# Two layers of conditioned mixture-of-experts with routed and shared experts

A Trainium2 kernel in raw Bass, and a series of changes to it. Each change is traced through the code, then its result is given.

The kernel runs two mixture-of-experts layers over T tokens in groups of `G` tiles of 128, with one instruction stream per engine and semaphores as the only ordering between them. In each layer the tensor engine transposes tokens and multiplies them, the vector engine builds routing slots, the scalar engine applies activations and PSUM copies, and the pool queue scatters the token rows in `disp` to `rows0` or `rows1` in DRAM. The sync queue loads inputs and weights, then streams the scattered rows back as expert blocks once the scatter semaphores have reached their counts. Expert gate/up weights are split into a rounded high part `w_guh` and a low part `w_gul`, and three matmuls into one PSUM bank combine them with the split tokens. Expert results are scattered to `back0` or `back1` and added to `acc`.

## The inputs

The reference program's inputs, by name, type and shape:

~~~text
x: float32 [128, 32, 128]
itok_B_0_15: int32 [128]
itok_B_0_8: int32 [128]
L0_cond_weights: float32 [16, 128, 128]
L0_cond_b: float32 [16, 128]
L0_ffn_w_router: float32 [16, 128]
L0_ffn_gate_up_proj: float32 [16, 128, 512]
L0_ffn_down_proj: float32 [16, 256, 128]
L0_ffn_w_gate: float32 [256, 128]
L0_ffn_w_up: float32 [256, 128]
L0_ffn_w_down: float32 [128, 256]
L1_cond_W1: float32 [10, 128, 32]
L1_cond_b1: float32 [10, 32]
L1_cond_W2: float32 [10, 32, 128]
L1_cond_b2: float32 [10, 128]
L1_cond_gamma: float32 [10, 128]
L1_cond_beta: float32 [10, 128]
L1_ffn_router_w: float32 [128, 8]
L1_ffn_w1: float32 [8, 128, 512]
L1_ffn_b1: float32 [8, 512]
L1_ffn_w2: float32 [8, 512, 128]
L1_ffn_b2: float32 [8, 128]
L1_ffn_sw1: float32 [128, 512]
L1_ffn_sb1: float32 [512]
L1_ffn_sw2: float32 [512, 128]
L1_ffn_sb2: float32 [128]
~~~

## The kernel

This version passes the check below. Parts that the changes do not touch are left out, as marked.

~~~python
import concourse.bass as bass
from concourse import mybir
from contextlib import ExitStack
def adaln_moe_two_layers(
    nc: bass.Bass,
    x: bass.AP,
    subj: bass.AP,
    lang: bass.AP,
    c0_w: bass.AP,
    c0_b: bass.AP,
    f0_router: bass.AP,
    f0_gate_up: bass.AP,
    f0_down: bass.AP,
    f0_sh_gate: bass.AP,
    f0_sh_up: bass.AP,
    f0_sh_down: bass.AP,
    c1_w1: bass.AP,
    c1_b1: bass.AP,
    c1_w2: bass.AP,
    c1_b2: bass.AP,
    c1_gamma: bass.AP,
    c1_beta: bass.AP,
# ... lines 23 to 32 left out
):
# ... lines 34 to 37 left out
    ALU = mybir.AluOpType
    ACT = mybir.ActivationFunctionType
    AX = mybir.AxisListType
    ds = bass.ds
    P = 128
    T, H = x.shape
    B = subj.shape[1]
    S = T // B
    NSUB = c0_w.shape[0]
# ... lines 47 to 49 left out
    NLANG = c1_b2.shape[0]
    A = c1_w1.shape[1] // NLANG
    E1, _, F1 = f1_w1.shape
    C1 = F1 // P
    TOP_K = 2
    CAP = min(max(4, -(-TOP_K * 5 * T // (4 * E1))), T)
    SHARED_SCALE = 0.1
    LN_EPS = 1e-5
    BIG = 2.0 ** 120
    TINY = 1.1920929e-07
    NT = T // P
    G = 4
    NG = NT // G
    GB = G * P // S
    GP = G * P
    QB = P // S
    NBLK = NT + E0 - 1
    NBLKP = -(-NBLK // 4) * 4
    U = 2
    UP = U * P
    GPE = CAP // UP
    NQ = E1 * GPE
    ROW = H + 1
    FAR = 65536
    DROP = 16384
    HID = NLANG * A
    NCH = -(-HID // P)
    TAIL = HID - (NCH - 1) * P
    LASTK = TAIL + NLANG
    KROWS = [P] * (NCH - 1) + [LASTK]
    assert CAP % UP == 0 and TAIL % 32 == 0 and NG % 2 == 0 and E1 % 2 == 0 and GPE % 2 == 1
    rows0 = nc.dram_tensor("rows0", (NBLKP * P, ROW), fp32).ap()
    back0 = nc.dram_tensor("back0", (T, H), fp32).ap()
    rows1 = nc.dram_tensor("rows1", (E1 * CAP, ROW), fp32).ap()
    back1 = nc.dram_tensor("back1", (TOP_K * T, H), fp32).ap()
# ... lines 85 to 91 left out
    with ctx:
        def sb(name, shape, dt=fp32):
            return ctx.enter_context(nc.sbuf_tensor(name, shape, dt))
        def sem(name):
            return ctx.enter_context(nc.semaphore(name))
        acc = sb("acc", [P, NT, H])
        featT = sb("featT", [P, T])
        disp = sb("disp", [P, NT, ROW])
        with ExitStack() as layer0:
            def sb0(name, shape, dt=fp32):
                return layer0.enter_context(nc.sbuf_tensor(name, shape, dt))
            c0w = sb0("c0w", [P, NSUB * H])
            w_dn = sb0("w_dn", [P, E0 * C0 * H])
            w_guh = sb0("w_guh", [P, E0 * F0x2], fp32r)
            w_gul = sb0("w_gul", [P, E0 * F0x2], fp32r)
        back = [[sb(f"back{k}_{g}", [P, G, H]) for g in range(NG)] for k in range(TOP_K)]
        y0g = [sb(f"y0g{k}", [P, G, H]) for k in range(4)]
        nrm = [sb(f"nrm{k}", [P, G, H]) for k in range(2)]
        w1r = [sb(f"w1r{k}", [P, F1]) for k in range(2)]
        w1h = [sb(f"w1h{k}", [P, F1], fp32r) for k in range(2)]
        w1l = [sb(f"w1l{k}", [P, F1], fp32r) for k in range(2)]
        w2r = [sb(f"w2r{k}", [P, C1, H]) for k in range(2)]
        NX = GPE
# ... lines 115 to 173 left out
        RT = NT // 4
        assert RT % G == 0
        W = NT * E0
# ... lines 177 to 210 left out
        PS = [ctx.enter_context(nc.psum_tensor(f"PS{i}", [P, 512], fp32)) for i in range(8)]
        x_ld = [sem(f"x_ld{g}") for g in range(NG)]
        ld_small = sem("ld_small")
        ld_c0w = sem("ld_c0w")
        ld_tab = sem("ld_tab")
        ld_sh0 = sem("ld_sh0")
        g_ld = [sem(f"g_ld{k}") for k in range(2)]
        g_hi = sem("g_hi")
        g_lo = sem("g_lo")
        e_xl = sem("e_xl")
        ld_dn = sem("ld_dn")
        ld_l1 = sem("ld_l1")
        zero0 = sem("zero0")
# ... lines 224 to 231 left out
        xT_done = sem("xT_done")
        pe_c = sem("pe_c")
        condA = sem("condA")
        condD = sem("condD")
# ... lines 236 to 242 left out
        sg0 = sem("sg0")
        mk0 = sem("mk0")
        pe_rank0 = sem("pe_rank0")
        slots0 = sem("slots0")
        blocks0 = sem("blocks0")
        scaled = sem("scaled")
        sc0 = [sem(f"sc0{k}") for k in range(2)]
        pe_gu = sem("pe_gu")
        sil_done = sem("sil_done")
        act_done = sem("act_done")
        pe_dn = sem("pe_dn")
        acc0 = sem("acc0")
        bx_ld = [sem(f"bx_ld{s}") for s in range(4)]
# ... lines 256 to 281 left out
        b_lg = sem("b_lg")
        b_lc = sem("b_lc")
        b_rk = sem("b_rk")
        b_bt = sem("b_bt")
        b_tk = sem("b_tk")
        ex_in = sem("ex_in")
        ex_out = sem("ex_out")
        mk1 = sem("mk1")
        pe_rank1 = sem("pe_rank1")
        slots1 = sem("slots1")
        codes0 = sem("codes0")
        codes1 = sem("codes1")
        sc1 = [[[sem(f"sc1_{k}{h}{b}") for b in range(2)] for h in range(2)] for k in range(2)]
        s_sp = sem("s_sp")
        s_gu = sem("s_gu")
        s_sl = sem("s_sl")
        s_dn = sem("s_dn")
        s_ac = sem("s_ac")
        gx_ld = [sem(f"gx_ld{k}") for k in range(NX)]
# ... lines 301 to 319 left out
        def at(ap, i):
            return ap[i] if isinstance(i, int) else ap[ds(i, 1)].squeeze(0)
        def residual(ops, eng, n):
            eng.wait_ge(y0_ld[n % 4], 16 * (n // 4 + 1))
            a = acc[:, n * G:(n + 1) * G, :]
            ops.tensor_tensor(a, a, y0g[n % 4][:, :, :], ALU.add).then_inc(x1_done, 1)
        def split_rounds(n):
            done = [min(m + max(m + 1 - NG // 2, 0), E0 // 2) if m > 0 else 0 for m in (n - 1, n)]
            return range(*done)
        assert split_rounds(NG - 1).stop == E0 // 2
        def tile(buf, i):
            return buf[:, i * P:(i + 1) * P]
        @block.sync
        def _(sp):
            sp.dma_start(acc[:, 0:G, :], x_g[0]).then_inc(x_ld[0], 16)
            sp.dma_start(w0off[:, :], subj).then_inc(ld_small, 16)
# ... lines 336 to 340 left out
                sp.dma_start(dst, src).then_inc(ld_tab, 16)
            for g in range(2, NG):
                sp.dma_start(acc[:, g * G:(g + 1) * G, :], x_g[g]).then_inc(x_ld[g], 16)
            sp.dma_start(shg[:, :], f0_sh_gate).then_inc(ld_sh0, 16)
            sp.dma_start(shu[:, :], f0_sh_up).then_inc(ld_sh0, 16)
            sp.dma_start(shd[:, :, :], f0_sh_down.rearrange("(c p) h -> p c h", p=P)).then_inc(ld_sh0, 16)
            sp.wait_ge(poolk, 3)
            zw = ROW * 4
            for r in range(0, NBLKP * P, P * 4):
                sp.dma_start(rows0[r:r + P * 4, :].rearrange("(p a) r -> p (a r)", p=P),
                             zrow[:, 0:zw]).then_inc(zero0, 16)
            sp.dma_start(w_dn[:, :].rearrange("p (e c h) -> p e c h", e=E0, c=C0),
                         f0_down.rearrange("e (c p) h -> p e c h", p=P)).then_inc(ld_dn, 16)
# ... lines 354 to 366 left out
            sp.dma_start(a_w2[TAIL:LASTK, c, :], c1_b2).then_inc(ld_l1, 16)
            sp.dma_start(a_b1[0:TAIL, c:c + 1], c1_b1[c * P:HID, :]).then_inc(ld_l1, 16)
            sp.dma_start(sw1[:, :], f1_sh_w1).then_inc(ld_l1, 16)
            sp.dma_start(sw2[:, :, :], f1_sh_w2.rearrange("(c p) h -> p c h", p=P)).then_inc(ld_l1, 16)
            sp.dma_start(sb1[:, :], f1_sh_b1).then_inc(ld_l1, 16)
            sp.dma_start(sb2[:, :], f1_sh_b2.partition_broadcast(P)).then_inc(ld_l1, 16)
            sp.wait_ge(pe_c, QB * NG)
            for r in range(E0 // 2):
                if r >= 2:
                    sp.wait_ge(g_lo, 2 * (r - 1))
                sp.dma_start(c0w[:, (r % 2) * 2 * F0x2:(r % 2 + 1) * 2 * F0x2].rearrange("p (e f) -> p e f", e=2),
                             f0_gate_up[2 * r:2 * r + 2].rearrange("e p f -> p e f")).then_inc(g_ld[r % 2], 16)
            def load_block(j, s, first=False):
                if not first:
                    sp.wait_ge(e_xt, j - 3)
                    sp.wait_ge(e_ix, j - 3)
                sp.dma_start(blk_x[s][:, :], at(rows0_b, j)).then_inc(bx_ld[s], 16)
            for k in range(2):
                sp.wait_ge(sc0[k], 16 * (NT // 2))
            for j in range(4):
                load_block(j, j, first=True)
            with sp.Fori(0, NBLKP // 4 - 1) as it:
                for s in range(4):
                    load_block(it * 4 + (4 + s), s)
            for s in range(4):
# ... lines 392 to 396 left out
            def load_weights(e, k, split=None):
                if split is not None:
                    sp.wait_ge(w_sp, split)
                sp.dma_start(w1r[k][:, :], at(f1_w1, e)).then_inc(w_ld[k], 16)
            def load_rest(e, k, free_at=None):
                if free_at is not None:
                    sp.wait_ge(q_oc, free_at)
                sp.dma_start(w2r[k][:, :, :], at(f1_w2, e).rearrange("(c p) h -> p c h", p=P)).then_inc(wb_ld[k], 16)
                sp.dma_start(b1r[k][:, :], at(f1_b1, e)).then_inc(wb_ld[k], 16)
                sp.dma_start(b2r[k][:, :], f1_b2[ds(e, 1), :].partition_broadcast(P)).then_inc(wb_ld[k], 16)
            def load_group(m, k, first=False):
                if not first:
                    sp.wait_ge(q_xt, m - (NX - 1))
                    sp.wait_ge(q_ix, m - (NX - 1))
                sp.dma_start(grp_x[k][:, :, :], at(rows1_q, m)).then_inc(gx_ld[k], 16)
            for e in range(2):
                load_weights(e, e)
                load_rest(e, e)
            for k in range(TOP_K):
                for h in range(2):
                    for b in range(2):
                        sp.wait_ge(sc1[k][h][b], 16 * (NT // 4))
            for m in range(NX):
                load_group(m, m, first=True)
            with sp.Fori(0, E1 // 2 - 1) as it:
                for u in range(2 * GPE):
                    load_group(it * (2 * GPE) + (NX + u), u % NX)
                    if u == 0:
# ... lines 425 to 442 left out
        def _(pool):
            gp = nc.gpsimd
            gp.memset(ident[:, :], 0.0).then_inc(poolk, 1)
            pool.wait_ge(poolk, 1)
            gp.affine_select(out=ident[:, :], in_=ident[:, :], compare_op=ALU.not_equal, fill=1.0,
                             base=0, pattern=[[-1, P]], channel_multiplier=1).then_inc(poolk, 1)
            gp.memset(zrow[:, :], 0.0).then_inc(poolk, 1)
            gp.memset(tri[:, :], -1.0).then_inc(poolk, 1)
            gp.memset(ones_b[:, :], 1.0).then_inc(poolk, 1)
            gp.memset(rst[:, :], 1.0).then_inc(poolk, 1)
            gp.memset(rst1[:, :], 1.0).then_inc(poolk, 1)
            pool.wait_ge(poolk, 7)
            gp.affine_select(out=tri[:, :], in_=tri[:, :], compare_op=ALU.is_ge, fill=0.0,
                             base=0, pattern=[[-1, P]], channel_multiplier=1).then_inc(poolk, 1)
            gp.memset(rst[:, :].rearrange("p (e i) -> p e i", i=NT)[:, :, 0:1], 0.0).then_inc(poolk, 1)
            gp.memset(rst1[:, :].rearrange("p (e i) -> p e i", i=RT)[:, :, 0:1], 0.0).then_inc(poolk, 1)
            gp.iota(rowI[:, :], pattern=[[1, 1]], base=0, channel_multiplier=1).then_inc(poolk, 1)
            gp.iota(codes[:, :], pattern=[[-P, NT]], base=FAR, channel_multiplier=-1,
                    allow_small_or_imprecise_dtypes=True).then_inc(poolk, 1)
            gp.iota(revE[:, :], pattern=[[-1, E0]], base=E0, channel_multiplier=0,
                    allow_small_or_imprecise_dtypes=True).then_inc(poolk, 1)
            gp.iota(baseE[:, :], pattern=[[CAP, E1]], base=-DROP, channel_multiplier=0,
                    allow_small_or_imprecise_dtypes=True).then_inc(poolk, 1)
            gp.iota(jrow[:, :], pattern=[[P, NBLKP]], base=0, channel_multiplier=0,
                    allow_small_or_imprecise_dtypes=True).then_inc(poolk, 1)
            gp.iota(colL[:, 0:HID], pattern=[[1, NLANG], [0, A]], base=0, channel_multiplier=0,
                    allow_small_or_imprecise_dtypes=True).then_inc(poolk, 1)
            gp.iota(colL[:, HID:NCH * P], pattern=[[1, NCH * P - HID]], base=0, channel_multiplier=0,
                    allow_small_or_imprecise_dtypes=True).then_inc(poolk, 1)
            gp.memset(ones_f[:, :], 1.0).then_inc(poolk, 1)
            gp.memset(epsc[:, :], LN_EPS).then_inc(poolk, 1)
            pool.wait_ge(poolk, 19)
            gp.tensor_copy(disp[:, :, H:ROW], codes[:, :].unsqueeze(2)).then_inc(codes0, 1)
            pool.wait_ge(zero0, 16 * (NBLKP // 4))
            pool.wait_ge(codes0, 1)
            for t in range(NT):
                if t % (NT // 2) == 0:
                    pool.wait_ge(slots0, t // (NT // 2) + 1)
                if t % G == 0:
                    pool.wait_ge(scaled, t + G)
                if t >= 2:
                    pool.wait_ge(sc0[t % 2], 16 * (t // 2))
                gp.indirect_dma_start(rows0, bass.IndirectOffsetOnAxis(ap=slot[:, 0, t:t + 1], axis=0),
                                      disp[:, t, :], None, bounds_check=NBLKP * P - 1,
                                      oob_is_err=False).then_inc(sc0[t % 2], 16)
            last_token = pool.to_reg(T - 1)
            with pool.Fori(0, NBLKP // 8) as it:
                for c in range(8):
                    s = c % 4
                    pool.wait_ge(e_oc, it * 8 + (c + 1))
                    pool.sem_inc(pool_turn)
                    gp.indirect_dma_start(back0, bass.IndirectOffsetOnAxis(ap=blk_i[c][:, 0:1], axis=0),
                                          blk_y[s][:, :], None, bounds_check=last_token,
                                          oob_is_err=False).then_inc(by_st[s], 16)
            pool.wait_ge(acc0, NG)
            pool.wait_ge(x1_done, 2)
            for n in range(2, NG):
                residual(gp, pool, n)
            pool.wait_ge(zero1, 16 * (E1 * CAP // (4 * P) + TOP_K * T // (8 * P)))
            HT = NT // 2
            for k in range(TOP_K):
                for t in range(NT):
                    if k == 0 and t % RT == 0:
                        pool.wait_ge(slots1, t // RT + 1)
                        pool.wait_ge(b_tk, (t + RT) // G)
                    if k == 1 and t == 0:
                        pool.wait_ge(slots1, NT // RT + 1)
                    h, i = t // HT, t % HT
                    if i >= 2:
                        pool.wait_ge(sc1[k][h][i % 2], 16 * (i // 2))
                    gp.indirect_dma_start(rows1, bass.IndirectOffsetOnAxis(ap=slot[:, k, t:t + 1], axis=0),
                                          disp[:, t, :], None, bounds_check=E1 * CAP - 1,
                                          oob_is_err=False).then_inc(sc1[k][h][i % 2], 16)
                    if (k, t) in ((0, NT - 8), (1, HT - 8)):
                        h = k
                        for b in range(2):
                            pool.wait_ge(sc1[0][h][b], 16 * (HT // 2))
                        half = slice(h * HT, (h + 1) * HT)
                        gp.tensor_scalar(disp[:, half, H:ROW], codes[:, half].unsqueeze(2), float(-T), None,
                                         ALU.add).then_inc(codes1, 1)
                        pool.wait_ge(codes1, h + 1)
            last_row = pool.to_reg(TOP_K * T - 1)
            with pool.Fori(0, E1 // 2) as it:
                for v in range(2 * GPE):
                    k = v % 2
                    pool.wait_ge(q_oc, it * (2 * GPE) + (v + 1))
                    pool.sem_inc(pool_turn)
                    for u in range(U):
                        gp.indirect_dma_start(back1, bass.IndirectOffsetOnAxis(ap=grp_i[v % NX][:, u:u + 1], axis=0),
                                              grp_y[k][:, u, :], None, bounds_check=last_row,
                                              oob_is_err=False).then_inc(gy_st[k], 16)
        @block.scalar
        def _(eng):
            sc = nc.scalar
            def cp(dst, src):
                return sc.activation(dst, src, ACT.Copy)
            eng.dma_start(c0w[:, :].rearrange("p (s h) -> p s h", s=NSUB),
                          c0_w.rearrange("s p h -> p s h")).then_inc(ld_c0w, 16)
            eng.preload_act_table(ACT.Sigmoid)
            def copy_x(n):
                eng.wait_ge(pe_xt, n + 1)
                cp(xT[n % 2][:, :], PS[0][:, :]).then_inc(xT_done, 1)
            copy_x(0)
            for n in range(NG + 1):
                if n < NG:
                    if n + 1 < NG:
                        copy_x(n + 1)
                    for b in range(2):
                        eng.wait_ge(pe_c, QB * n + b + 1)
                        cp(condS[b * S:(b + 1) * S, :, :],
                           PS[1 + b][0:S, :].rearrange("p (i h) -> p i h", h=H)).then_inc(condA, 1)
                if n >= 1:
                    eng.wait_ge(pe_tok, n)
                    cp(disp[:, (n - 1) * G:n * G, 0:H],
                       PS[7][:, :].rearrange("p (i h) -> p i h", h=H)).then_inc(tok_done, 1)
            eng.wait_ge(mx0, 1)
            sc.activation(score[:, :], m1[:, :], ACT.Sigmoid).then_inc(sg0, 1)
            eng.preload_act_table(ACT.Silu)
            eng.wait_ge(sg0, 1)
            eng.wait_ge(tok_done, NG)
            for n in range(NG):
                for c in range(C0):
                    eng.wait_ge(pe_gu, 2 * C0 * n + 2 * c + 1)
                    if n >= 1:
                        eng.wait_ge(act_done, C0 * (n - 1) + c + 1)
                    sc.activation(sil[:, c, :], PS[2 * c][:, :], ACT.Silu).then_inc(sil_done, 1)
                for t in range(n * 2 * G, min((n + 1) * 2 * G, NT)):
                    sc.activation(disp[:, t, 0:H], disp[:, t, 0:H], ACT.Copy,
                                  scale=score[:, t:t + 1]).then_inc(scaled, 1)
                for r in split_rounds(n):
                    eng.wait_ge(g_ld[r % 2], 16 * (r // 2 + 1))
                    for e in (2 * r, 2 * r + 1):
                        cp(w_guh[:, e * F0x2:(e + 1) * F0x2],
                           c0w[:, e % 4 * F0x2:(e % 4 + 1) * F0x2]).then_inc(g_hi, 1)
            def copy_xT(j, k):
                eng.wait_ge(e_xt, j + 1)
                cp(blk_xh[k][:, :], PS[5 + k][:, 0:P]).then_inc(e_xc, 1)
            def silu(j, k):
                eng.wait_ge(e_gu, j + 1)
                sc.activation(blk_s[k][:, :], PS[k][:, 0:F0], ACT.Silu).then_inc(e_sl, 1)
            def copy_aT(j, k):
                eng.wait_ge(e_ta, j + 1)
                cp(blk_aT[k][:, :], PS[2 + k][:, 0:F0]).then_inc(e_at, 1)
            def act_stage(j, k, first=False, last=False):
                if not last:
                    copy_xT(j + 1, 1 - k)
                silu(j, k)
                if not first:
                    copy_aT(j - 1, 1 - k)
            copy_xT(0, 0)
            for j in range(4):
                act_stage(j, j % 2, first=j == 0)
            with eng.Fori(0, NBLKP // 4 - 2) as it:
                for s in range(4):
                    act_stage(it * 4 + (4 + s), s % 2)
            for j in range(NBLKP - 4, NBLKP):
                act_stage(j, j % 2, last=j == NBLKP - 1)
            copy_aT(NBLKP - 1, (NBLKP - 1) % 2)
            eng.wait_ge(ld_l1, 16 * (2 * (NCH - 1) + 8))
            def copy_x1(n):
                eng.wait_ge(b_xt, n + 1)
                cp(xh[n % 2][:, :], PS[0][:, :]).then_inc(b_xc, 1)
            def copy_rows(m):
                eng.wait_ge(b_bt, m + 1)
                cp(disp[:, m * G:(m + 1) * G, 0:H],
                   PS[6][:, :].rearrange("p (i h) -> p i h", h=H)).then_inc(b_tk, 1)
            def shared1_silu(n):
                for c in range(C1):
                    eng.wait_ge(s_gu, C1 * n + c + 1)
                    eng.wait_ge(b_w2, NG)
                    if n >= 2:
                        eng.wait_ge(s_dn, n - 1)
                    sc.activation(act[n % 2][:, c, :], PS[c][:, :], ACT.Silu,
                                  bias=sb1[:, c:c + 1]).then_inc(s_sl, 1)
            copy_x1(0)
            for n in range(NG + 2):
# ... lines 619 to 635 left out
                if 1 <= n < NG + 1:
                    eng.wait_ge(b_nb, n)
                    for i in range(G):
                        ins = sc.activation(nrm[k][:, i, :], nrm[k][:, i, :], ACT.Identity,
                                            scale=rstd[k][:, i:i + 1], bias=nmr[k][:, i:i + 1])
                    ins.then_inc(b_nm, 1)
                if n == NG:
                    eng.preload_act_table(ACT.Silu)
# ... lines 644 to 649 left out
            def q_copy(q, k):
                eng.wait_ge(q_xt, q + 1)
                cp(xh[k][:, 0:UP], PS[0][:, 0:UP]).then_inc(q_xc, 1)
            def q_silu(q, k, e, biases=None):
                if biases is not None:
                    eng.wait_ge(wb_ld[e], biases)
                for c in range(C1):
                    if c % 2 == 0:
                        eng.wait_ge(q_gu, q * (C1 // 2) + (c // 2 + 1))
                    sc.activation(act[k][:, c, 0:UP], PS[1 + k * (C1 // 2) + c // 2][:, (c % 2) * UP:(c % 2 + 1) * UP],
                                  ACT.Silu, bias=b1r[e][:, c:c + 1]).then_inc(q_sl, 1)
            def q_stage(q, b, it48=0, last=False):
                if not last:
                    q_copy(q + 1, (b + 1) % 2)
                q_silu(q, b % 2, b // GPE % 2,
                       it48 + (b // (2 * GPE) + 1) * 48 if b % GPE == 0 else None)
# ... lines 666 to 672 left out
            for g in range(NG):
                eng.wait_ge(fy_ld[g], 16 * TOP_K)
                for i in range(G):
                    ins = sc.activation(back[1][g][:, i, :], back[1][g][:, i, :], ACT.Copy,
                                        scale=wk[:, 1, g * G + i:g * G + i + 1])
                ins.then_inc(f_sc, 1)
        @block.vector
        def _(dve):
            v = nc.vector
            chain = [0]
            def link(ins):
                chain[0] += 1
                ins.then_inc(dch, 1)
                dve.wait_ge(dch, chain[0])
            def bc(ap, shape):
                return ap.to_broadcast(shape)
# ... lines 689 to 701 left out
            def first_max(vals, ne, keys, out, i0, n):
                shape = [P, n, ne]
                w3 = lambda a: a[:, i0 * ne:(i0 + n) * ne].rearrange("p (i e) -> p i e", e=ne)
                top, best = m1[:, i0:i0 + n], m3[:, i0:i0 + n]
                link(v.tensor_reduce(top, w3(vals), AX.X, ALU.max))
                link(v.tensor_tensor(w3(keys), w3(vals), bc(top.unsqueeze(2), shape), ALU.is_equal))
                link(v.tensor_tensor(w3(keys), w3(keys), bc(revE[:, E0 - ne:E0].unsqueeze(1), shape), ALU.mult))
                link(v.tensor_reduce(best, w3(keys), AX.X, ALU.max))
                link(v.tensor_tensor(out, w3(keys), bc(best.unsqueeze(2), shape), ALU.is_equal))
# ... lines 711 to 713 left out
            for n in range(NG + 1):
# ... lines 715 to 721 left out
                if n < NG:
                    for b in range(2, 4):
                        dve.wait_ge(pe_c, QB * n + b + 1)
                        v.tensor_copy(condS[b * S:(b + 1) * S, :, :],
                                      PS[1 + b][0:S, :].rearrange("p (i h) -> p i h", h=H)).then_inc(condD, 1)
# ... lines 727 to 738 left out
            def glu0(n):
                for c in range(C0):
                    dve.wait_ge(sil_done, C0 * n + c + 1)
                    dve.wait_ge(pe_gu, 2 * C0 * n + 2 * c + 2)
                    if n >= 2:
                        dve.wait_ge(pe_dn, n - 1)
                    v.tensor_tensor(act[n % 2][:, c, :], PS[2 * c + 1][:, :], sil[:, c, :],
                                    ALU.mult).then_inc(act_done, 1)
            def add0(n):
                dve.wait_ge(pe_dn, n + 1)
                a = acc[:, n * G:(n + 1) * G, :]
                v.tensor_tensor(a, a, PS[4][:, :].rearrange("p (i h) -> p i h", h=H), ALU.add).then_inc(acc0, 1)
# ... lines 751 to 759 left out
            link(v.tensor_tensor_scan(endE[:, :], ones_f[:, :], padF[:, :], 0.0, ALU.mult, ALU.add))
            link(v.tensor_tensor(padF[:, :], endE[:, :], padF[:, :], ALU.subtract))
            dve.wait_ge(pe_rank0, 2)
            HN = NT // 2
            for h in range(2):
                own = lambda a: et(a, NT)[:, :, h * HN:(h + 1) * HN]
                link(v.tensor_tensor(own(t3[:, :]), own(PS[5][:, :]), bc(padF[:, :].unsqueeze(2), [P, E0, HN]),
                                     ALU.add))
                link(v.tensor_tensor(own(t3[:, :]), own(t3[:, :]), own(mask[:, :]), ALU.mult))
                link(v.tensor_reduce(slotF[:, 0, h * HN:(h + 1) * HN], own(t3[:, :]).rearrange("p e i -> p i e"),
                                     AX.X, ALU.add))
                v.tensor_copy(slot[:, 0, h * HN:(h + 1) * HN], slotF[:, 0, h * HN:(h + 1) * HN]).then_inc(slots0, 1)
            def split_gate_up(r):
                for e in (2 * r, 2 * r + 1):
                    w = c0w[:, e % 4 * F0x2:(e % 4 + 1) * F0x2]
                    high, low = (a[:, e * F0x2:(e + 1) * F0x2] for a in (w_guh, w_gul))
                    dve.wait_ge(g_hi, e + 1)
                    v.tensor_tensor(low, w, high.bitcast(fp32), ALU.subtract).then_inc(g_lo, 1)
            for n in range(1, NG + 1):
                if n < NG:
                    glu0(n)
                    for r in split_rounds(n):
                        split_gate_up(r)
                add0(n - 1)
                if n == 1:
                    link(v.tensor_tensor(cmpj[:, :, :], bc(jrow[:, :].unsqueeze(2), [1, NBLKP, E0 - 1]),
                                         bc(endE[0:1, 0:E0 - 1].unsqueeze(1), [1, NBLKP, E0 - 1]), ALU.is_ge))
                    link(v.tensor_reduce(bexp[:, :], cmpj[:, :, :], AX.X, ALU.add))
                    v.tensor_scalar(w_at[:, 0:NBLKP, 0], bexp[:, :], float(F0x2), None, ALU.mult)
                    v.tensor_scalar(w_at[:, 2:NBLKP + 2, 1], bexp[:, :], float(C0 * H), None,
                                    ALU.mult).then_inc(blocks0, 1)
            def index(c, turn):
                dve.wait_ge(bx_ld[c % 4], turn * 32 + (c // 4 + 1) * 16)
                v.tensor_scalar(blk_i[c][:, :], blk_x[c % 4][:, H:ROW], -1.0, float(FAR), ALU.mult,
                                ALU.add).then_inc(e_ix, 1)
            def low(j, k):
                dve.wait_ge(e_xc, j + 1)
                v.tensor_tensor(blk_xl[k][:, :], PS[5 + k][:, 0:P], blk_xh[k][:, :].bitcast(fp32),
                                ALU.subtract).then_inc(e_xl, 1)
            def glu(j, k):
                dve.wait_ge(e_sl, j + 1)
                v.tensor_tensor(blk_a[k][:, :], PS[k][:, F0:F0x2], blk_s[k][:, :], ALU.mult).then_inc(e_ac, 1)
            def result(j, s, stored=None):
                dve.wait_ge(e_dn, j + 1)
                if stored is not None:
                    dve.wait_ge(by_st[s], stored)
                v.tensor_copy(blk_y[s][:, :], PS[4 if s % 2 == 0 else 7][:, 0:H]).then_inc(e_oc, 1)
            def dve_stage(j, c, turn=0, stored=None):
                if not (isinstance(j, int) and j + 1 == NBLKP):
                    low(j + 1, (c + 1) % 2)
                index(c, turn)
                glu(j, c % 2)
                if not (isinstance(j, int) and j < 2):
                    result(j - 2, (c - 2) % 4, stored)
# ... lines 814 to 824 left out
            WE = NT * E1
# ... lines 826 to 838 left out
            def first_choices(r):
                cols = slice(r * RT * E1, (r + 1) * RT * E1)
                first_max(lg, E1, t2, by_t(mask[:, cols], RT), r * RT, RT)
                link(v.tensor_tensor_scan(seen[:, cols], rst1[:, :], mask[:, cols], 0.0, ALU.mult, ALU.add))
                v.engine_nop().then_inc(mk1, 1)
            def first_slots(r):
                dve.wait_ge(pe_rank1, r + 1)
                last = et(seen[:, r * RT * E1:(r + 1) * RT * E1], RT)[:, :, RT - 1]
                if r == 0:
                    link(v.tensor_copy(before[:, :], last))
                else:
                    link(v.tensor_tensor(before[:, :], before[:, :], last, ALU.add))
                choice_slots(0, r * RT, RT, PS[7][:, WE:WE + RT * E1])
            def x1_low(n):
                dve.wait_ge(b_xc, n + 1)
                if n >= 2:
                    dve.wait_ge(b_w1, NCH * (n - 1))
                v.tensor_tensor(xl[n % 2][:, :], PS[0][:, :], xh[n % 2][:, :].bitcast(fp32),
                                ALU.subtract).then_inc(b_xl, 1)
            dve.wait_ge(ld_l1, 16 * (2 * (NCH - 1) + 8))
            link(v.tensor_copy(a_w1h[:, :], a_w1[:, :]))
            v.tensor_tensor(a_w1l[:, :], a_w1[:, :], a_w1h[:, :].bitcast(fp32), ALU.subtract).then_inc(b_ws, 1)
            link(v.tensor_copy(sw1h[:, :], sw1[:, :]))
            v.tensor_tensor(sw1l[:, :], sw1[:, :], sw1h[:, :].bitcast(fp32), ALU.subtract).then_inc(b_ws, 1)
            def split_features(n):
                dve.wait_ge(b_w1, NCH * min(NG - 1 + n, NG))
                if n >= 2:
                    dve.wait_ge(s_gu, C1 * (n - 1))
                f = featT[:, n * GP:(n + 1) * GP]
                link(v.tensor_copy(xh[n % 2][:, :], f))
                v.tensor_tensor(xl[n % 2][:, :], f, xh[n % 2][:, :].bitcast(fp32), ALU.subtract).then_inc(s_sp, 1)
            for n in range(2):
                residual(v, dve, n)
            x1_low(0)
            for n in range(NG + 3):
# ... lines 874 to 879 left out
                if 1 <= n < NG + 1:
# ... lines 881 to 891 left out
                    for i in range(G):
                        ins = v.bn_aggr(mv[:, i, :], bn6[:, i, :])
                    ins.then_inc(b_var, 1)
                if 2 <= n < NG + 2:
                    g = n - 2
# ... lines 897 to 907 left out
                if n >= 3:
                    m = n - 3
                    dve.wait_ge(b_lg, m + 1)
                    v.tensor_copy(lg[:, m * G * E1:(m + 1) * G * E1], PS[7][:, 0:G * E1]).then_inc(b_lc, 1)
                    if (m + 1) * G % RT == 0:
                        dve.wait_ge(b_lc, m + 1)
                        first_choices((m + 1) * G // RT - 1)
            def add1(n):
                dve.wait_ge(s_dn, n + 1)
                a = acc[:, n * G:(n + 1) * G, :]
                link(v.scalar_tensor_tensor(out=a, in0=PS[4][:, :].rearrange("p (i h) -> p i h", h=H),
                                            scalar=SHARED_SCALE, in1=a, op0=ALU.mult, op1=ALU.add))
                v.tensor_tensor(a, a, bc(sb2[:, :].unsqueeze(1), [P, G, H]), ALU.add).then_inc(s_ac, 1)
            link(v.tensor_reduce(m1[:, :], te(lg[:, 0:WE], E1), AX.X, ALU.max))
            v.tensor_tensor(te(t1[:, 0:WE], E1), te(lg[:, 0:WE], E1), bc(m1[:, :].unsqueeze(2), L3),
                            ALU.subtract).then_inc(ex_in, 1)
            first_slots(NT // RT - 1)
            split_features(1)
# ... lines 926 to 957 left out
            def q_index(k, turn):
                dve.wait_ge(gx_ld[k], turn * 16 + 16)
                v.tensor_scalar(grp_i[k][:, :], grp_x[k][:, :, H], -1.0, float(FAR), ALU.mult,
                                ALU.add).then_inc(q_ix, 1)
            def q_low(q, k):
                dve.wait_ge(q_xc, q + 1)
                v.tensor_tensor(xl[k][:, 0:UP], PS[0][:, 0:UP], xh[k][:, 0:UP].bitcast(fp32),
                                ALU.subtract).then_inc(q_xl, 1)
            def split_weights(k, loaded, e2):
                dve.wait_ge(w_ld[k], loaded)
                v.tensor_copy(w1h[k][:, :], w1r[k][:, :]).then_inc(w_sp, 1)
                dve.wait_ge(w_sp, e2 + 1)
                v.tensor_tensor(w1l[k][:, :], w1r[k][:, :], w1h[k][:, :].bitcast(fp32), ALU.subtract).then_inc(w_sp, 1)
            def q_result(q, k, e, turn=None):
                dve.wait_ge(q_dn, q + 1)
                if turn is not None:
                    dve.wait_ge(gy_st[k], turn * (16 * U))
                v.tensor_tensor(grp_y[k][:, :, :], PS[5 + k][:, 0:UP].rearrange("p (u h) -> p u h", h=H),
                                bc(b2r[e][:, :].unsqueeze(1), [P, U, H]), ALU.add).then_inc(q_oc, 1)
# ... lines 977 to 1009 left out
        def _(pe):
            def tr(dst, src, k=P):
                return nc.tensor.transpose(dst, src, ident[0:k, 0:k])
            def x_in(n):
                pe.wait_ge(x_ld[n], 16)
                if n >= 1:
                    pe.wait_ge(xT_done, n)
                for i in range(G):
                    last = tr(tile(PS[0], i), acc[:, n * G + i, :])
                last.then_inc(pe_xt, 1)
            def keep_busy(bank, n):
                for _ in range(n):
                    mm(bank[:, :], ident[:, :], zrow[:, 0:512], start=True, stop=True)
# ... lines 1023 to 1026 left out
            for n in range(NG + 1):
# ... lines 1028 to 1039 left out
                if n < NG:
# ... lines 1041 to 1047 left out
                    for b in range(QB):
                        for i in range(G):
                            t = i * QB + b
                            last = mm(PS[1 + b][0:S, i * H:(i + 1) * H],
                                      xT[n % 2][:, t * S:(t + 1) * S], c0w[:, ds(offs[t], H)],
                                      start=True, stop=True)
                        last.then_inc(pe_c, 1)
                if n == 0:
                    pe.wait_ge(dve_ready, 2)
# ... lines 1057 to 1073 left out
            def shared0_up(n):
                for c in range(C0):
                    for w, b in ((shg, 2 * c), (shu, 2 * c + 1)):
                        if n >= 1:
                            pe.wait_ge(act_done, C0 * (n - 1) + c + 1)
                        mm(PS[b][:, :], w[:, c * P:(c + 1) * P], featT[:, n * GP:(n + 1) * GP],
                           start=True, stop=True).then_inc(pe_gu, 1)
# ... lines 1081 to 1101 left out
            def x_tr(j, s, turn, k):
                pe.wait_ge(bx_ld[s], turn * 16 + 16)
                tr(PS[5 + k][:, 0:P], blk_x[s][:, 0:H]).then_inc(e_xt, 1)
            def gate_up(j, k, off):
                pe.wait_ge(e_xl, j + 1)
                high, low = (w[:, ds(off, F0x2)] for w in (w_guh, w_gul))
                mm(PS[k][:, :], blk_xh[k][:, :], high, start=True, stop=False)
                mm(PS[k][:, :], blk_xh[k][:, :], low, start=False, stop=False)
                mm(PS[k][:, :], blk_xl[k][:, :], high, start=False, stop=True).then_inc(e_gu, 1)
            def a_tr(j, k):
                pe.wait_ge(e_ac, j + 1)
                for c in range(C0):
                    last = tr(tile(PS[2 + k], c), tile(blk_a[k], c))
                last.then_inc(e_ta, 1)
            def down(j, k, off, first=False):
                pe.wait_ge(e_at, j + 1)
                if not first:
                    pe.wait_ge(e_oc, j - 1)
                for c in range(C0):
                    last = mm(PS[4 if k == 0 else 7][:, 0:H], blk_aT[k][:, c * P:(c + 1) * P],
                              w_dn[:, ds(off + c * H, H)], start=c == 0, stop=c == C0 - 1)
                last.then_inc(e_dn, 1)
            def offsets(j, n):
                _, vals = nc.values_load_multi_w_load_instructions(
                    w_at[0:1, ds(j, n), :].rearrange("o j k -> o (j k)"), engines=(mybir.EngineType.PE,), min_val=0,
                    max_val=(E0 - 1) * max(F0x2, C0 * H),
                    skip_runtime_bounds_check_because="a count of at most E0 - 1, times the stride")
                return vals[0::2], [nc.s_assert_within(
                    v, 0, (E0 - 1) * C0 * H, skip_runtime_bounds_check_because="the down weights' stride")
                    for v in vals[1::2]]
# ... lines 1132 to 1134 left out
            pe.wait_ge(tok_done, NG)
            pe.wait_ge(g_lo, E0)
            pe.wait_ge(ld_dn, 16)
            def pe_stages(j0, turn, offs_g, offs_d):
# ... lines 1139 to 1159 left out
            def x1_in(n):
                pe.wait_ge(x1_done, n + 1)
                if n >= 1:
                    pe.wait_ge(b_xl, n)
                for i in range(G):
                    last = tr(tile(PS[0], i), acc[:, n * G + i, :])
                last.then_inc(b_xt, 1)
            WE = NT * E1
            def rank1(r):
                cols = slice(r * RT * E1, (r + 1) * RT * E1)
                pos = PS[7][:, WE:WE + RT * E1]
                pe.wait_ge(mk1, r + 1)
                pe.wait_ge(b_lc, (r + 1) * RT // G)
                mm(pos, tri[:, :], mask[:, cols], start=True, stop=False)
                last = mm(pos, ones_b[:, :], seen[:, cols], start=False, stop=r == 0)
# ... lines 1175 to 1178 left out
            def shared1_up(n, chunks=range(C1)):
                pe.wait_ge(s_sp, n + 1)
                for c in chunks:
                    if n >= 1:
                        pe.wait_ge(s_sl, C1 * (n - 1) + c + 1)
                    high, low = sw1h[:, c * P:(c + 1) * P], sw1l[:, c * P:(c + 1) * P]
                    mm(PS[c][:, :], high, xh[n % 2][:, :], start=True, stop=False)
                    mm(PS[c][:, :], high, xl[n % 2][:, :], start=False, stop=False)
                    mm(PS[c][:, :], low, xh[n % 2][:, :], start=False, stop=True).then_inc(s_gu, 1)
            keep_busy(PS[1], 7)
            pe.wait_ge(b_ws, 2)
            x1_in(0)
            for n in range(NG + 3):
# ... lines 1192 to 1235 left out
                if n >= 3:
                    m = n - 3
                    pe.wait_ge(b_xn, m + 1)
                    if m >= 1:
                        pe.wait_ge(b_lc, m)
                        if m * G >= RT:
                            pe.wait_ge(b_rk, m * G // RT)
                        pe.wait_ge(b_tk, m)
                    for i in range(G):
                        last = mm(PS[7][:, i * E1:(i + 1) * E1], tile(featT, m * G + i), rt1[:, :],
                                  start=True, stop=True)
                    last.then_inc(b_lg, 1)
                    for i in range(G):
                        last = tr(tile(PS[6], i), tile(featT, m * G + i))
                    last.then_inc(b_bt, 1)
            def shared1_down(n):
                pe.wait_ge(s_sl, C1 * (n + 1))
# ... lines 1253 to 1262 left out
            shared1_up(2, range(C1 // 2))
            pe.wait_ge(b_tk, NG)
            pe.wait_ge(mk1, NT // RT + 1)
            mm(PS[6][:, 0:E1], ones_b[:, :], before[:, :], start=True, stop=True)
# ... lines 1267 to 1273 left out
            def q_tr(k, turn):
                pe.wait_ge(gx_ld[k], turn * 16 + 16)
                for u in range(U):
                    last = tr(tile(PS[0], u), grp_x[k][:, u, 0:H])
                last.then_inc(q_xt, 1)
# ... lines 1279 to 1305 left out
            def q_args(b, it2=0, it4=0):
                return (b % 2, b // GPE % 2, (b - 1) // GPE % 2, (b + 1) % NX, it2 + (b + 1) // NX,
                        it4 + 2 * (b // GPE + 1) if b % GPE == 0 else None)
# ... lines 1309 to 1321 left out
def kernel(**inputs):
# ... lines 1323 to 1362 left out
    args = [nc.dram_tensor(f"in_{k}", a.shape, mybir.dt.from_np(a.dtype), kind="ExternalInput").ap()
            for k, a in arrays.items()]
    res = nc.dram_tensor("out_x", (nb * ns, h), mybir.dt.float32, kind="ExternalOutput").ap()
# ... lines 1366 to 1369 left out
~~~

## The check

Each version is built for the chip and then run in the instruction-level simulator with its race detector on. The run must end, and the outputs must be finite and agree with the reference within bounds. A version can fail by a data race (a PSUM bank conflict among them), a semaphore race, a deadlock, NaN or inf, wrong values, a read of memory that it has not written, or a refusal by the build. The simulator fills memory that was never written with NaN and refuses most reads of bytes that still belong to an earlier tile.

## Change 1, to the kernel above

~~~diff
--- before.py
+++ after.py
@@ -214,7 +214,7 @@
         ld_c0w = sem("ld_c0w")
         ld_tab = sem("ld_tab")
         ld_sh0 = sem("ld_sh0")
-        g_ld = [sem(f"g_ld{k}") for k in range(2)]
+        g_ld = [sem(f"g_ld{r}") for r in range(E0 // 2)]
         g_hi = sem("g_hi")
         g_lo = sem("g_lo")
         e_xl = sem("e_xl")
@@ -246,7 +246,7 @@
         slots0 = sem("slots0")
         blocks0 = sem("blocks0")
         scaled = sem("scaled")
-        sc0 = [sem(f"sc0{k}") for k in range(2)]
+        sc0 = sem("sc0")
         pe_gu = sem("pe_gu")
         sil_done = sem("sil_done")
         act_done = sem("act_done")
@@ -291,7 +291,7 @@
         slots1 = sem("slots1")
         codes0 = sem("codes0")
         codes1 = sem("codes1")
-        sc1 = [[[sem(f"sc1_{k}{h}{b}") for b in range(2)] for h in range(2)] for k in range(2)]
+        sc1 = [[sem(f"sc1_{k}{h}") for h in range(2)] for k in range(2)]
         s_sp = sem("s_sp")
         s_gu = sem("s_gu")
         s_sl = sem("s_sl")
@@ -381,8 +381,7 @@
                     sp.wait_ge(e_xt, j - 3)
                     sp.wait_ge(e_ix, j - 3)
                 sp.dma_start(blk_x[s][:, :], at(rows0_b, j)).then_inc(bx_ld[s], 16)
-            for k in range(2):
-                sp.wait_ge(sc0[k], 16 * (NT // 2))
+            sp.wait_ge(sc0, 16 * NT)
             for j in range(4):
                 load_block(j, j, first=True)
             with sp.Fori(0, NBLKP // 4 - 1) as it:
@@ -414,8 +413,7 @@
                 load_rest(e, e)
             for k in range(TOP_K):
                 for h in range(2):
-                    for b in range(2):
-                        sp.wait_ge(sc1[k][h][b], 16 * (NT // 4))
+                    sp.wait_ge(sc1[k][h], 16 * (NT // 2))
             for m in range(NX):
                 load_group(m, m, first=True)
             with sp.Fori(0, E1 // 2 - 1) as it:
@@ -480,11 +478,9 @@
                     pool.wait_ge(slots0, t // (NT // 2) + 1)
                 if t % G == 0:
                     pool.wait_ge(scaled, t + G)
-                if t >= 2:
-                    pool.wait_ge(sc0[t % 2], 16 * (t // 2))
                 gp.indirect_dma_start(rows0, bass.IndirectOffsetOnAxis(ap=slot[:, 0, t:t + 1], axis=0),
                                       disp[:, t, :], None, bounds_check=NBLKP * P - 1,
-                                      oob_is_err=False).then_inc(sc0[t % 2], 16)
+                                      oob_is_err=False).then_inc(sc0, 16)
             last_token = pool.to_reg(T - 1)
             with pool.Fori(0, NBLKP // 8) as it:
                 for c in range(8):
@@ -507,16 +503,12 @@
                         pool.wait_ge(b_tk, (t + RT) // G)
                     if k == 1 and t == 0:
                         pool.wait_ge(slots1, NT // RT + 1)
-                    h, i = t // HT, t % HT
-                    if i >= 2:
-                        pool.wait_ge(sc1[k][h][i % 2], 16 * (i // 2))
                     gp.indirect_dma_start(rows1, bass.IndirectOffsetOnAxis(ap=slot[:, k, t:t + 1], axis=0),
                                           disp[:, t, :], None, bounds_check=E1 * CAP - 1,
-                                          oob_is_err=False).then_inc(sc1[k][h][i % 2], 16)
+                                          oob_is_err=False).then_inc(sc1[k][t // HT], 16)
                     if (k, t) in ((0, NT - 8), (1, HT - 8)):
                         h = k
-                        for b in range(2):
-                            pool.wait_ge(sc1[0][h][b], 16 * (HT // 2))
+                        pool.wait_ge(sc1[0][h], 16 * HT)
                         half = slice(h * HT, (h + 1) * HT)
                         gp.tensor_scalar(disp[:, half, H:ROW], codes[:, half].unsqueeze(2), float(-T), None,
                                          ALU.add).then_inc(codes1, 1)
~~~

The change makes `g_ld` a list of `E0 // 2` semaphores, gives the scatters one `sc0` and one `sc1[k][h]` per choice and half, and removes the waits between scatters. Two things are to be checked: whether every wait on `sc0` and `sc1` asks for the full count of all scatters that increment that semaphore, and whether each increment of `g_ld` matches the index and count its waiter uses.

The layer-0 loop `for t in range(NT)` issues NT scatters, each adding 16 to `sc0`, and the printed wait on it is `sp.wait_ge(sc0, 16 * NT)`. In layer 1 each `sc1[k][t // HT]` receives HT scatters. Its waits are `sp.wait_ge(sc1[k][h], 16 * (NT // 2))` and `pool.wait_ge(sc1[0][h], 16 * HT)`, with HT equal to `NT // 2`. The pool wait comes when all HT scatters of that half have been issued, and it stands before the `tensor_scalar` that overwrites the code column they read. Every wait therefore names the total, which no subset of scatters can reach.

Load r adds 16 to `g_ld[r % 2]`, and the scalar queue waits on that entry for `16 * (r // 2 + 1)`. Since r is below `E0 // 2`, the index stays inside the list. From r = 2, `sp.wait_ge(g_lo, 2 * (r - 1))` holds load r until round r - 2 is subtracted, which follows the scalar copy that waited for load r - 2. Each entry has at most one load in flight, and its counts rise 16 at a time.

Verdict: it passes the check.

Result: the version passed the check.

## Change 2, on top of change 1

~~~diff
--- before.py
+++ after.py
@@ -214,7 +214,7 @@
         ld_c0w = sem("ld_c0w")
         ld_tab = sem("ld_tab")
         ld_sh0 = sem("ld_sh0")
-        g_ld = [sem(f"g_ld{r}") for r in range(E0 // 2)]
+        g_ld = [sem(f"g_ld{k}") for k in range(2)]
         g_hi = sem("g_hi")
         g_lo = sem("g_lo")
         e_xl = sem("e_xl")
@@ -478,6 +478,8 @@
                     pool.wait_ge(slots0, t // (NT // 2) + 1)
                 if t % G == 0:
                     pool.wait_ge(scaled, t + G)
+                if t >= 2:
+                    pool.wait_ge(sc0, 16 * (t - 1))
                 gp.indirect_dma_start(rows0, bass.IndirectOffsetOnAxis(ap=slot[:, 0, t:t + 1], axis=0),
                                       disp[:, t, :], None, bounds_check=NBLKP * P - 1,
                                       oob_is_err=False).then_inc(sc0, 16)
@@ -503,6 +505,8 @@
                         pool.wait_ge(b_tk, (t + RT) // G)
                     if k == 1 and t == 0:
                         pool.wait_ge(slots1, NT // RT + 1)
+                    if t % HT >= 2:
+                        pool.wait_ge(sc1[k][t // HT], 16 * (t % HT - 1))
                     gp.indirect_dma_start(rows1, bass.IndirectOffsetOnAxis(ap=slot[:, k, t:t + 1], axis=0),
                                           disp[:, t, :], None, bounds_check=E1 * CAP - 1,
                                           oob_is_err=False).then_inc(sc1[k][t // HT], 16)
~~~

The change returns `g_ld` to two semaphores and makes the pool queue wait on the shared `sc0` or `sc1[k][t // HT]` before each scatter from the third on. Two things are to be checked: whether each index used on `g_ld` stays within its two entries, and whether the count `16 * (t - 1)`, and its `sc1` counterpart, can be reached only when every scatter it stands for has landed.

Load r increments `g_ld[r % 2]`, and the scalar queue waits on the same index for `16 * (r // 2 + 1)`. Both use entries 0 and 1 only, and `sp.wait_ge(g_lo, 2 * (r - 1))` keeps load r behind the use of load r - 2. The two entries suffice.

On the pool queue scatters 0 and 1 are issued with no wait on `sc0` between them, and each adds 16. Before scatter 2 the new line waits for `16 * (t - 1)` = 16, one scatter's worth with two in flight. The Trainium skill's page "DMA: Bandwidth & Descriptors" says that 16 engines finish independently and post +1 each. Ten from scatter 0 and six from scatter 1 also make 16, so the count does not identify scatter 0. The `sc1` count has the same fault, but its scatters come later on the queue.

On a chip no data would be harmed, because the wait only delays another scatter and the readers wait for the full counts. The check's rule against ambiguous waits is broken.

Verdict: it fails with a semaphore race.

Result: the version failed with a semaphore race.

~~~text
SemaphoreRace: Pool (I-474) waits for semaphore $145 sc0 >= 16, which can be met by Pool (I-468) (incremented it to 16) and also by Pool (I-471) (incremented it to 32): on hardware the wait may pass after either.
~~~

## Change 3, on top of change 1

~~~diff
--- before.py
+++ after.py
@@ -103,6 +103,8 @@
             c0w = sb0("c0w", [P, NSUB * H])
             w_dn = sb0("w_dn", [P, E0 * C0 * H])
             w_guh = sb0("w_guh", [P, E0 * F0x2], fp32r)
+            with nc.sbuf_tensor("w_raw", [P, E0 * F0x2], fp32) as w_raw:
+                pass
             w_gul = sb0("w_gul", [P, E0 * F0x2], fp32r)
         back = [[sb(f"back{k}_{g}", [P, G, H]) for g in range(NG)] for k in range(TOP_K)]
         y0g = [sb(f"y0g{k}", [P, G, H]) for k in range(4)]
@@ -324,9 +326,7 @@
             a = acc[:, n * G:(n + 1) * G, :]
             ops.tensor_tensor(a, a, y0g[n % 4][:, :, :], ALU.add).then_inc(x1_done, 1)
         def split_rounds(n):
-            done = [min(m + max(m + 1 - NG // 2, 0), E0 // 2) if m > 0 else 0 for m in (n - 1, n)]
-            return range(*done)
-        assert split_rounds(NG - 1).stop == E0 // 2
+            return range(max(n - 3, 0) * (E0 // 2) // (NG - 2), max(n - 2, 0) * (E0 // 2) // (NG - 2))
         def tile(buf, i):
             return buf[:, i * P:(i + 1) * P]
         @block.sync
@@ -344,6 +344,9 @@
             sp.dma_start(shg[:, :], f0_sh_gate).then_inc(ld_sh0, 16)
             sp.dma_start(shu[:, :], f0_sh_up).then_inc(ld_sh0, 16)
             sp.dma_start(shd[:, :, :], f0_sh_down.rearrange("(c p) h -> p c h", p=P)).then_inc(ld_sh0, 16)
+            for r in range(E0 // 2):
+                sp.dma_start(w_raw[:, r * 2 * F0x2:(r + 1) * 2 * F0x2].rearrange("p (e f) -> p e f", e=2),
+                             f0_gate_up[2 * r:2 * r + 2].rearrange("e p f -> p e f")).then_inc(g_ld[r], 16)
             sp.wait_ge(poolk, 3)
             zw = ROW * 4
             for r in range(0, NBLKP * P, P * 4):
@@ -370,12 +373,6 @@
             sp.dma_start(sw2[:, :, :], f1_sh_w2.rearrange("(c p) h -> p c h", p=P)).then_inc(ld_l1, 16)
             sp.dma_start(sb1[:, :], f1_sh_b1).then_inc(ld_l1, 16)
             sp.dma_start(sb2[:, :], f1_sh_b2.partition_broadcast(P)).then_inc(ld_l1, 16)
-            sp.wait_ge(pe_c, QB * NG)
-            for r in range(E0 // 2):
-                if r >= 2:
-                    sp.wait_ge(g_lo, 2 * (r - 1))
-                sp.dma_start(c0w[:, (r % 2) * 2 * F0x2:(r % 2 + 1) * 2 * F0x2].rearrange("p (e f) -> p e f", e=2),
-                             f0_gate_up[2 * r:2 * r + 2].rearrange("e p f -> p e f")).then_inc(g_ld[r % 2], 16)
             def load_block(j, s, first=False):
                 if not first:
                     sp.wait_ge(e_xt, j - 3)
@@ -471,6 +468,11 @@
             gp.memset(epsc[:, :], LN_EPS).then_inc(poolk, 1)
             pool.wait_ge(poolk, 19)
             gp.tensor_copy(disp[:, :, H:ROW], codes[:, :].unsqueeze(2)).then_inc(codes0, 1)
+            for e in range(E0):
+                cols = slice(e * F0x2, (e + 1) * F0x2)
+                pool.wait_ge(g_hi, e + 1)
+                gp.tensor_tensor(w_gul[:, cols], w_raw[:, cols], w_guh[:, cols].bitcast(fp32),
+                                 ALU.subtract).then_inc(g_lo, 1)
             pool.wait_ge(zero0, 16 * (NBLKP // 4))
             pool.wait_ge(codes0, 1)
             for t in range(NT):
@@ -547,6 +549,11 @@
                     eng.wait_ge(pe_tok, n)
                     cp(disp[:, (n - 1) * G:n * G, 0:H],
                        PS[7][:, :].rearrange("p (i h) -> p i h", h=H)).then_inc(tok_done, 1)
+                    for r in split_rounds(n):
+                        eng.wait_ge(g_ld[r], 16)
+                        for e in (2 * r, 2 * r + 1):
+                            cp(w_guh[:, e * F0x2:(e + 1) * F0x2],
+                               w_raw[:, e * F0x2:(e + 1) * F0x2]).then_inc(g_hi, 1)
             eng.wait_ge(mx0, 1)
             sc.activation(score[:, :], m1[:, :], ACT.Sigmoid).then_inc(sg0, 1)
             eng.preload_act_table(ACT.Silu)
@@ -561,11 +568,6 @@
                 for t in range(n * 2 * G, min((n + 1) * 2 * G, NT)):
                     sc.activation(disp[:, t, 0:H], disp[:, t, 0:H], ACT.Copy,
                                   scale=score[:, t:t + 1]).then_inc(scaled, 1)
-                for r in split_rounds(n):
-                    eng.wait_ge(g_ld[r % 2], 16 * (r // 2 + 1))
-                    for e in (2 * r, 2 * r + 1):
-                        cp(w_guh[:, e * F0x2:(e + 1) * F0x2],
-                           c0w[:, e % 4 * F0x2:(e % 4 + 1) * F0x2]).then_inc(g_hi, 1)
             def copy_xT(j, k):
                 eng.wait_ge(e_xt, j + 1)
                 cp(blk_xh[k][:, :], PS[5 + k][:, 0:P]).then_inc(e_xc, 1)
@@ -761,17 +763,9 @@
                 link(v.tensor_reduce(slotF[:, 0, h * HN:(h + 1) * HN], own(t3[:, :]).rearrange("p e i -> p i e"),
                                      AX.X, ALU.add))
                 v.tensor_copy(slot[:, 0, h * HN:(h + 1) * HN], slotF[:, 0, h * HN:(h + 1) * HN]).then_inc(slots0, 1)
-            def split_gate_up(r):
-                for e in (2 * r, 2 * r + 1):
-                    w = c0w[:, e % 4 * F0x2:(e % 4 + 1) * F0x2]
-                    high, low = (a[:, e * F0x2:(e + 1) * F0x2] for a in (w_guh, w_gul))
-                    dve.wait_ge(g_hi, e + 1)
-                    v.tensor_tensor(low, w, high.bitcast(fp32), ALU.subtract).then_inc(g_lo, 1)
             for n in range(1, NG + 1):
                 if n < NG:
                     glu0(n)
-                    for r in split_rounds(n):
-                        split_gate_up(r)
                 add0(n - 1)
                 if n == 1:
                     link(v.tensor_tensor(cmpj[:, :, :], bc(jrow[:, :].unsqueeze(2), [1, NBLKP, E0 - 1]),
~~~

The change loads all gate/up weights early into `w_raw`, released before `w_gul` is reserved, makes the high copies in the token loop, and moves the low split to the pool queue. Two things are to be checked: whether `w_raw` bytes stay intact from their load until the subtraction writing `w_gul` has read them, and whether `split_rounds` over that loop covers each round once, so `g_hi` and `g_lo` reach `E0`.

`w_raw` and `w_gul` each hold `E0 * F0x2` four-byte elements, so column c of one is column c of the other. The sync queue loads round r with 16 on its own `g_ld[r]`, and the scalar queue copies experts 2r and 2r + 1 after `eng.wait_ge(g_ld[r], 16)`. The Trainium skill's page "TensorE: Matmul & The Clock Gate" calls that queue strict FIFO, so `pool.wait_ge(g_hi, e + 1)` passes once copies 0 to e are complete. The subtraction then reads columns `cols` and overwrites those same columns, element by element. Weights still needed stay intact.

`split_rounds` runs for n from 1 to NG. It is empty for n = 1 and 2, starts at 0 for n = 3, and each stop equals the next start. At n = NG the stop is `E0 // 2`. Every round is copied once, so `g_hi` reaches E0, the pool loop brings `g_lo` to E0, and `pe.wait_ge(g_lo, E0)` passes. The scalar loop waits on `pe_xt`, `pe_c`, `pe_tok` and `g_ld`, none of which the later scatters raise, so no circle forms.

Verdict: it passes the check.

Result: the version passed the check.
